# A change to a kernel

A Trainium2 kernel in raw Bass. Each change is traced through the code before it is run; then its result is given, and at the end why.

## The inputs

From the reference program:

~~~python
kernel_name = 'mk_xattn_ffn_d2_seqx_r4_b799e8'
~~~

The reference program's inputs, by name, type and shape:

~~~text
x: float32 [8, 256, 256]
ctx_1024: float32 [8, 256, 256]
mask_BxSxS2_bk1: bool [8, 256, 256]
L0_xattn_Wq: float32 [256, 256]
L0_xattn_bq: float32 [256]
L0_xattn_Wk: float32 [256, 256]
L0_xattn_bk: float32 [256]
L0_xattn_Wv: float32 [256, 256]
L0_xattn_bv: float32 [256]
L0_xattn_Wo: float32 [256, 256]
L0_xattn_bo: float32 [256]
L0_ffn_w_gate: float32 [704, 256]
L0_ffn_w_up: float32 [704, 256]
L0_ffn_w_down: float32 [256, 704]
L1_xattn_W_Q: float32 [256, 1024]
L1_xattn_W_K: float32 [256, 1024]
L1_xattn_W_V: float32 [256, 1024]
L1_xattn_W_O: float32 [1024, 256]
L1_ffn_w1: float32 [256, 1024]
L1_ffn_b1: float32 [1024]
L1_ffn_w2: float32 [1024, 256]
L1_ffn_b2: float32 [256]
~~~

## The kernel

This version passes the check below. Parts that the changes do not touch are left out, as marked.

~~~python
from contextlib import ExitStack
import concourse.bass as bass
from concourse import mybir
F32 = mybir.dt.float32
U8 = mybir.dt.uint8
I32 = mybir.dt.int32
ALU = mybir.AluOpType
ACT = mybir.ActivationFunctionType
AX_X = mybir.AxisListType.X
P = 128
BATCH, SEQ, DM = 8, 256, 256
GROUP = 512
TILES = GROUP // P
GROUPS = BATCH * SEQ // GROUP
KC = DM // P
HEADS = 16
DK0, DK1 = 16, 64
PAD0 = 32
QUADS = HEADS * PAD0 // P
PAIRS = HEADS * DK1 // P
UNITS = HEADS * (GROUP // SEQ)
FF0, FF1 = 704, 1024
FC0 = -(-FF0 // P)
FC1 = FF1 // P
BLOCK = 16
LN_EPS = 1e-5
CLIP = 1e-12
MASKED = -1.0e30
FIX = 1.5 * 2.0 ** 15
STEP = 0.25
KNOT = 1.5 * 2.0 ** 21
DOWN = STEP / 2 - 2.0 ** -9
EXPONENT = 0x7F800000
GRID = 1.5 * 2.0 ** 22
TIES_DOWN = 1.0 + 2.0 ** -21
PRING, TRING = 5, 3
LEAD = 3
GELUS = 5
AHEAD, BEHIND = 2, 2
FINISH_AT = range(8, 8 + 4 * TILES, 4)
VALUES_AT = {1: [(0, 0)], 2: [(0, 1)], TILES: [(1, 0), (1, 1)]}
VALUES_TILES = 2
KEYS_EARLY = 2
HALF_FF = FF0 // 2
PIECE = 384
PIECES_FIRST = 5
WHOLE_AFTER = (1,2,3)
PIECES_FROM, PIECE_EVERY = 4, 5
class Jobs:
    def __init__(self):
        self.turns = [0] * 8
        self.place = {}
    def add(self, key, bank):
        self.place[key] = (bank, self.turns[bank])
        self.turns[bank] += 1
class Pass:
    def __init__(self, jobs, ahead, again, turn):
        self.jobs, self.ahead, self.again, self.turn = jobs, ahead, again, turn
    def count(self, key, done):
        bank, n = self.jobs.place[key]
        return self.turn * self.again[bank] + (self.ahead[bank] + n + done)
def jobs_layer0(with_last_layer):
    jobs = Jobs()
    for m in range(QUADS):
        jobs.add(("k0", m), m)
    if with_last_layer:
        for t in range(TILES):
            jobs.add(("v0", t), 4 + t)
    for c in range(KC):
        jobs.add(("xT0", c), c)
    if with_last_layer:
        jobs_last_hidden(jobs)
    for m in range(QUADS):
        jobs.add(("q0", m), m)
    if with_last_layer:
        jobs_last_out(jobs)
    else:
        for t in range(TILES):
            jobs.add(("v0", t), 4 + t)
    for i in range(UNITS):
        jobs.add(("s0", i), i % 4)
        jobs.add(("t0", i), 4 + i % 2)
    for q in range(QUADS):
        jobs.add(("pv0", q), 6 + q % 2)
    for q in range(QUADS):
        jobs.add(("sum0", q), q)
    for t in range(TILES):
        jobs.add(("o0", t), 4 + t)
    return jobs
def jobs_last_hidden(jobs):
    for c in range(KC):
        jobs.add(("xT3", c), 2 + c)
    for m in range(FC1):
        jobs.add(("f", m), m % 4)
def jobs_last_out(jobs):
    for t in range(TILES):
        jobs.add(("o2", t), 4 + t)
def jobs_weights(weight_jobs):
    jobs = Jobs()
    for n in range(len(weight_jobs)):
        jobs.add(("w", n), n % 8)
    return jobs
def jobs_middle():
    jobs = Jobs()
    for m in range(PAIRS):
        jobs.add(("k1", m), m)
    for c in range(KC):
        jobs.add(("xT1", c), 4 + c)
    for t in range(TILES + 2):
        if t < TILES:
            for n in range(4):
                jobs.add(("gu", t, n), n)
        for tile, n in VALUES_AT.get(t, []):
            jobs.add(("v1", tile, n), n if t >= TILES else 6 + n)
        if t >= 2:
            jobs.add(("d", t - 2), 6 + t % 2)
        if 1 <= t <= TILES:
            for n in range(2):
                jobs.add(("hT", t - 1, n), 4 + n)
    for t in range(VALUES_TILES, TILES):
        for n in range(2):
            jobs.add(("v1", t, n), (2 * t - 2 + n) % 4)
    for c in range(KC):
        jobs.add(("xT2", c), 4 + c)
    for m in range(PAIRS):
        jobs.add(("q1", m), m)
    for i in range(UNITS):
        jobs.add(("s1", i), i % 4)
        jobs.add(("t1", i), 4 + i % 2)
    for p in range(PAIRS):
        jobs.add(("pv1", p), 6 + p % 2)
    for t in range(TILES):
        jobs.add(("o1", t), 4 + t)
    return jobs
def jobs_last_layer():
    jobs = Jobs()
    jobs_last_hidden(jobs)
    jobs_last_out(jobs)
    return jobs
def unit0(i):
    return i // 8, i // 4 % 2, i % 4
def unit1(i):
    return i // 4, i // 2 % 2, i % 2
def xattn_ffn_twice(nc, x, ctxT, mask, wq0, bq0, wk0, bk0, wv0, bv0, wo0, wgate, wup, wdown,
                    wq1, wk1, wv1, wo1, w1, b1, w2, b2, ident, spread, out):
    up_blocks = [(w, r, c) for w in range(2) for r in range(FC0) for c in range(KC)]
    down_blocks = [(2, r, c) for r in range(KC) for c in range(FC0)]
    weight_blocks = up_blocks + down_blocks
    weight_jobs = [weight_blocks[n:n + 4] for n in range(0, len(weight_blocks), 4)]
    opening, weights, middle, crossing, closing = (
        jobs_layer0(False), jobs_weights(weight_jobs), jobs_middle(), jobs_layer0(True), jobs_last_layer())
    nothing = [0] * 8
    before_loop = [a + b for a, b in zip(opening.turns, weights.turns)]
    before_last = [a + b for a, b in zip(before_loop, middle.turns)]
    in_turn = [a + b for a, b in zip(middle.turns, crossing.turns)]
    def opening_pass():
        return Pass(opening, nothing, nothing, 0)
    def weights_pass():
        return Pass(weights, opening.turns, nothing, 0)
    def middle_pass(g):
        return Pass(middle, before_loop, in_turn, g)
    def crossing_pass(g):
        return Pass(crossing, before_last, in_turn, g)
    def closing_pass():
        return Pass(closing, before_last, in_turn, GROUPS - 1)
    with ExitStack() as ctx:
        def sb(name, shape, dt=F32):
            return ctx.enter_context(nc.sbuf_tensor(name, shape, dt))
        def sem(name):
            return ctx.enter_context(nc.semaphore(name))
        bank = [ctx.enter_context(nc.psum_tensor(f"bank{b}", [P, 512], F32)) for b in range(8)]
        wq0_s, wk0_s = sb("wq0_s", [P, KC, QUADS * P]), sb("wk0_s", [P, KC, QUADS * P])
        wv0_s, wo0_s = sb("wv0_s", [P, KC, DM]), sb("wo0_s", [P, QUADS, DM])
        wgu_s = sb("wgu_s", [P, KC, 2, FF0])
        wd_s = sb("wd_s", [P, FC0, DM])
        wq1_s, wk1_s, wv1_s = (sb(n, [P, KC, HEADS * DK1]) for n in ("wq1_s", "wk1_s", "wv1_s"))
        wo1_s = sb("wo1_s", [P, PAIRS, DM])
        w1_s, w2_s = sb("w1_s", [P, KC, FF1]), sb("w2_s", [P, FC1, DM])
        bq0_s, bk0_s, b1_s = sb("bq0_s", [P, QUADS]), sb("bk0_s", [P, QUADS]), sb("b1_s", [P, FC1])
        bv0_s, b2_s = sb("bv0_s", [P, DM]), sb("b2_s", [P, DM])
        ident_s, spread_s = sb("ident_s", [P, P]), sb("spread_s", [P, P])
        holder = sb("holder", [P, 1 + UNITS])
        minus_half = sb("minus_half", [P, TILES])
        gelu_bias = sb("gelu_bias", [P, 3])
        x_s, ctxT_s = sb("x_s", [P, TILES, DM]), sb("ctxT_s", [P, KC, GROUP])
        mask_s, maskbias = sb("mask_s", [P, 4, SEQ // 4], I32), sb("maskbias", [P, 4, SEQ])
        res_a, res_b = sb("res_a", [P, TILES, DM]), sb("res_b", [P, TILES, DM])
        xn, xnT = sb("xn", [P, TILES, DM]), sb("xnT", [P, KC, GROUP])
        ffn_out = sb("ffn_out", [P, TILES, DM])
        stats, moments = sb("stats", [P, TILES, 6]), sb("moments", [P, TILES, 2])
        var_eps, rstd = sb("var_eps", [P, TILES]), sb("rstd", [P, TILES])
        v0 = sb("v0", [P, TILES, HEADS, PAD0])
        big_q, big_k, big_v, big_c = (sb(n, [P, 8, GROUP]) for n in ("big_q", "big_k", "big_v", "big_c"))
        ring = sb("ring", [P, PRING + TRING, 2 * SEQ])
        row_max, row_sum, row_inv = (sb(n, [P, UNITS, 2]) for n in ("row_max", "row_sum", "row_inv"))
        block_max, scale, inv_scale = (sb(n, [P, 3 * PIECE // BLOCK]) for n in ("block_max", "scale", "inv_scale"))
        xn0 = res_a
        k0, q0 = big_k[:, 0:QUADS, :], big_k[:, QUADS:2 * QUADS, :]
        c0raw, c0 = big_c[:, 0:QUADS, :], big_c[:, QUADS:2 * QUADS, :]
        q1, k1, c1 = big_q, big_k, big_c
        v1 = big_v[:, :, :].rearrange("p (t n) c -> p t (n c)", t=TILES)
        hT = big_c[:, 0:FC0, :]
        yT = big_q
        gelu_buf = [big[:, 4 * n:4 * n + 4, :] for big, n in ((big_v, 0), (big_v, 1), (big_c, 0), (big_c, 1), (ring, 0))]
        xn0T = ring[:, 4:4 + KC, :]
        probs = [ring[:, n, :].rearrange("p (a k) -> p a k", a=2) for n in range(PRING)]
        probsT = [ring[:, PRING + n, :].rearrange("p (a q) -> p a q", a=2) for n in range(TRING)]
        flat_ring = ring[:, :, :].rearrange("p n c -> p (n c)")
        fp4_temps = flat_ring[:, 0:1024], flat_ring[:, 1024:2048]
        hid = [flat_ring[:, 2048 + n * FC0 * P:2048 + (n + 1) * FC0 * P] for n in range(2)]
        gate_raw = big_q[:, :, :].rearrange("p a b -> p (a b)")[:, 0:FC0 * DM].rearrange("p (r k) -> p r k", k=DM)
        up_raw = big_q[:, :, :].rearrange("p a b -> p (a b)")[:, FC0 * DM:2 * FC0 * DM].rearrange("p (r k) -> p r k", k=DM)
        down_raw = big_v[:, 0:3, :].rearrange("p a b -> p (a b)").rearrange("p (r k) -> p r k", r=KC)
        weight_pieces = [raw.rearrange("p r k -> p (r k)")[:, n:n + PIECE] for raw in (gate_raw, up_raw) for n in range(0, FC0 * DM, PIECE)]
        weight_pieces += [down_raw[:, r, n * HALF_FF:(n + 1) * HALF_FF] for r in range(KC) for n in range(2)]
        shared_pieces = len(weight_pieces) - len(WHOLE_AFTER)
        def piece(n):
            cols = weight_pieces[n].shape[-1]
            blocks, of = cols // BLOCK, n % 2 * (PIECE // BLOCK)
            return (weight_pieces[n].rearrange("p (b e) -> p b e", e=BLOCK), scale[:, of:of + blocks], inv_scale[:, of:of + blocks],
                    big_v[:, 3 + n % 2, 0:cols], big_v[:, 5 + n % 2, 0:cols])
        keys_loaded, values_loaded, queries_loaded = sem("keys_loaded"), sem("values_loaded"), sem("queries_loaded")
        rest_loaded, gate_loaded, fp4_loaded, l1_loaded = sem("rest_loaded"), sem("gate_loaded"), sem("fp4_loaded"), sem("l1_loaded")
        x_loaded, ctx_loaded, mask_loaded = sem("x_loaded"), sem("ctx_loaded"), sem("mask_loaded")
        stored, out_free = sem("stored"), sem("out_free")
        consts_set, fp4_cleared = sem("consts_set"), sem("fp4_cleared")
        bq0_scaled, wscale, wnormal, wstep, wquant, wwhole = sem("bq0_scaled"), sem("wscale"), sem("wnormal"), sem("wstep"), sem("wquant"), sem("wwhole")
        filled = [sem(f"filled{b}") for b in range(8)]
        drained = [sem(f"drained{b}") for b in range(8)]
        ln_stats, ln_moments, ln_var, ln_rstd, xn_ready = (sem(n) for n in ("ln_stats", "ln_moments", "ln_var", "ln_rstd", "xn_ready"))
        quant = sem("quant")
        max0, inv0, clipped0 = sem("max0"), sem("inv0"), sem("clipped0")
        bias_ready, exp1, inv1, norm1_dve, norm1_pool = (sem(n) for n in ("bias_ready", "exp1", "inv1", "norm1_dve", "norm1_pool"))
        silu_ready, hid_ready = sem("silu_ready"), sem("hid_ready")
        g_knot, g_line, g_low, g_high, g_relu, g_diff, y_ready = (sem(n) for n in ("g_knot", "g_line", "g_low", "g_high", "g_relu", "g_diff", "y_ready"))
        o_bias, o_round, out_ready = sem("o_bias"), sem("o_round"), sem("out_ready")
        def is_filled(at, key):
            return filled[at.jobs.place[key][0]], at.count(key, 1)
        def is_drained(at, key):
            return drained[at.jobs.place[key][0]], at.count(key, 1)
        def psum(at, key):
            return bank[at.jobs.place[key][0]]
        def fill(at, key):
            return filled[at.jobs.place[key][0]]
        def drain(at, key):
            return drained[at.jobs.place[key][0]]
# ... lines 247 to 253 left out
            def load_group(g):
                sp.dma_start(x_s[:], x_d[bass.ds(g, 1)].rearrange("a p t d -> p (a t) d")).then_inc(x_loaded, 16)
            def load_ctx(g):
                src = ctxT_d[bass.ds(g, 1)].rearrange("a p c n -> p (a c) n")
                sp.dma_start(ctxT_s[:], src).then_inc(ctx_loaded, 16)
            def load_mask(g):
                src = mask_d[bass.ds(g, 1)].rearrange("a p m k -> p (a m) k")
                sp.dma_start(mask_s[:], src).then_inc(mask_loaded, 16)
            def store_group(g):
                for t in range(TILES):
                    sp.wait_ge(out_ready, g * TILES + t + 1)
                    dst = out_d[bass.ds(g, 1), t].rearrange("a p d -> p (a d)")
                    sp.dma_start(dst, res_b[:, t, :]).then_inc(stored, 16)
                sp.wait_ge(stored, g * (16 * TILES) + 16 * TILES)
                sp.sem_inc(out_free, 1)
# ... lines 269 to 298 left out
            def ln_power(n):
                pool.wait_ge(ln_var, n + 1)
                pool.tensor_tensor(rstd[:], var_eps[:], minus_half[:], ALU.pow).then_inc(ln_rstd, 1)
            def mask_to_bias():
                pool.tensor_scalar(maskbias[:], mask_s[:].bitcast(U8), MASKED, None, ALU.mult).then_inc(bias_ready, 1)
            def normalize_second_heads(g):
                for i in range(UNITS):
                    if unit1(i)[2] == 1:
                        pool.wait_ge(inv1, g * UNITS + i + 1)
                        for a in range(2):
                            ins = pool.tensor_tensor(probs[i % PRING][:, a, :], probs[i % PRING][:, a, :],
                                                     row_inv[:, i, a:a + 1].to_broadcast([P, SEQ]), ALU.mult)
                        ins.then_inc(norm1_pool, 1)
            def gelu_difference(g, m, buf):
                pool.wait_ge(g_high, g * FC1 + m + 1)
                pool.tensor_tensor(buf[:, 2, :], buf[:, 3, :], buf[:, 2, :], ALU.subtract).then_inc(g_diff, 1)
            def gelu_finish(g, m, buf):
                pool.wait_ge(g_relu, g * FC1 + m + 1)
                pool.wait_ge(g_line, g * (3 * FC1) + 3 * m + 3)
                pool.tensor_tensor(yT[:, m, :], buf[:, 1, :], buf[:, 0, :], ALU.add).then_inc(y_ready, 1)
            def gelu(g):
                for m in range(FC1 + 1):
                    if m < FC1:
                        gelu_difference(g, m, gelu_buf[m % GELUS])
                    if m >= 1:
                        gelu_finish(g, m - 1, gelu_buf[(m - 1) % GELUS])
            def normalize_piece(n):
                src, sc, inv, val, pw = piece(n)
                pool.wait_ge(wscale, 4 * n + 4)
                pool.tensor_tensor(val.rearrange("p (b e) -> p b e", e=BLOCK), src, inv.unsqueeze(2).to_broadcast(list(src.shape)),
                                   ALU.mult).then_inc(wnormal, 1)
            def round_piece(n):
                src, sc, inv, val, pw = piece(n)
                pool.wait_ge(wstep, 2 * n + 2)
                pool.tensor_tensor(val, val, pw, ALU.add).then_inc(wquant, 1)
                pool.wait_ge(wquant, 3 * n + 1)
                pool.tensor_tensor(val, val, pw, ALU.subtract).then_inc(wquant, 1)
                pool.wait_ge(wquant, 3 * n + 2)
                pool.tensor_tensor(src, val.rearrange("p (b e) -> p b e", e=BLOCK), sc.unsqueeze(2).to_broadcast(list(src.shape)),
                                   ALU.mult).then_inc(wquant, 1)
# ... lines 339 to 362 left out
        def _(act):
            def columns_first(w):
                return w.rearrange("(c p) n -> p c n", p=P)
# ... lines 366 to 389 left out
            def evacuate_xT(at, s, dst):
                for c in range(KC):
                    key = (f"xT{s}", c)
                    act.wait_ge(*is_filled(at, key))
                    act.activation(dst[:, c, :], psum(at, key)[:], ACT.Copy).then_inc(drain(at, key), 1)
            def evacuate_probsT(at, s, u):
                key = (f"t{s}", u)
                act.wait_ge(*is_filled(at, key))
                act.activation(probsT[u % TRING][:, :, :].rearrange("p a q -> p (a q)"), psum(at, key)[:], ACT.Copy).then_inc(drain(at, key), 1)
            def hidden(at, m, buf):
                act.wait_ge(*is_filled(at, ("f", m)))
                act.activation(buf[:, 0, :], psum(at, ("f", m))[:], ACT.Identity, bias=b1_s[:, m:m + 1]).then_inc(drain(at, ("f", m)), 1)
            def gelu_ends(g, m, buf):
                act.wait_ge(g_knot, g * (4 * FC1) + 4 * m + 4)
                act.activation(buf[:, 3, :], buf[:, 2, :], ACT.Gelu, bias=gelu_bias[:, 0:1]).then_inc(g_low, 1)
                act.wait_ge(g_low, g * FC1 + m + 1)
                act.activation(buf[:, 2, :], buf[:, 2, :], ACT.Gelu, bias=gelu_bias[:, 1:2]).then_inc(g_high, 1)
            def gelu_above(g, m, buf):
                act.activation(buf[:, 0, :], buf[:, 0, :], ACT.Relu, bias=gelu_bias[:, 2:3]).then_inc(g_relu, 1)
            def layer0_query(at, m):
                act.wait_ge(*is_filled(at, ("q0", m)))
                act.activation(q0[:, m, :], psum(at, ("q0", m))[:], ACT.Identity, bias=bq0_s[:, m:m + 1],
                               scale=float(DK0) ** -0.5).then_inc(drain(at, ("q0", m)), 1)
# ... lines 413 to 425 left out
            def layer0_inputs(at):
                for m in range(QUADS):
                    act.wait_ge(*is_filled(at, ("k0", m)))
                    act.activation(k0[:, m, :], psum(at, ("k0", m))[:], ACT.Identity, bias=bk0_s[:, m:m + 1]).then_inc(drain(at, ("k0", m)), 1)
                evacuate_xT(at, 0, xn0T)
            def layer0_heads(at, units):
                for i in range(UNITS + LEAD + 1):
                    if 0 <= i - LEAD < UNITS:
                        evacuate_probsT(at, 0, i - LEAD)
                    if i < UNITS:
                        act.wait_ge(max0, units + i + 1)
                        for a in range(2):
                            ins = act.activation(probs[i % PRING][:, a, :], psum(at, ("s0", i))[:, a * SEQ:(a + 1) * SEQ], ACT.Exp,
                                                 bias=row_max[:, i, a:a + 1], accum_out=row_sum[:, i, a:a + 1])
                        ins.then_inc(drain(at, ("s0", i)), 1)
                    if i >= 8 + LEAD and (i - LEAD) % 8 == 0:
                        quad = (i - LEAD) // 8 - 1
                        key = ("pv0", quad)
                        act.wait_ge(*is_filled(at, key))
                        act.activation(c0raw[:, quad, :], psum(at, key)[:], ACT.Copy).then_inc(drain(at, key), 1)
            def evacuate_values(at, t, n):
                key = ("v1", t, n)
                act.wait_ge(*is_filled(at, key))
                act.activation(v1[:, t, 512 * n:512 * (n + 1)], psum(at, key)[:], ACT.Copy).then_inc(drain(at, key), 1)
            def layer1_exp(at, i):
                act.wait_ge(*is_drained(at, ("s1", i)))
                for a in range(2):
                    ins = act.activation(probs[i % PRING][:, a, :], probs[i % PRING][:, a, :], ACT.Exp, scale=-1.0,
                                         bias=row_max[:, i, a:a + 1], accum_out=row_sum[:, i, a:a + 1])
                ins.then_inc(exp1, 1)
            def fp4_and_layer1(at, g):
# ... lines 457 to 460 left out
                for t in range(TILES + 1):
                    if t < TILES:
                        for n in range(2):
# ... lines 464 to 466 left out
                            act.activation(hid[t % 2][:, n * HALF_FF:(n + 1) * HALF_FF], psum(at, ("gu", t, n))[:, 0:HALF_FF],
                                           ACT.Silu).then_inc(drain(at, ("gu", t, n)), 1)
                    for tile, n in VALUES_AT.get(t, []):
                        evacuate_values(at, tile, n)
                    if t >= 1:
# ... lines 472 to 480 left out
                for m in range(PAIRS):
                    act.wait_ge(*is_filled(at, ("q1", m)))
                    act.activation(q1[:, m, :], psum(at, ("q1", m))[:], ACT.Copy, scale=float(DK1) ** -0.5).then_inc(drain(at, ("q1", m)), 1)
                    if m >= PAIRS - LEAD:
                        layer1_exp(at, m - (PAIRS - LEAD))
                for i in range(LEAD, UNITS + LEAD + 1):
                    if 0 <= i - LEAD < UNITS:
                        evacuate_probsT(at, 1, i - LEAD)
                    if i < UNITS:
                        layer1_exp(at, i)
                    if i >= 4 + LEAD and (i - LEAD) % 4 == 0:
                        pair = (i - LEAD) // 4 - 1
                        key = ("pv1", pair)
                        act.wait_ge(*is_filled(at, key))
                        act.activation(c1[:, pair, :], psum(at, key)[:], ACT.Copy).then_inc(drain(at, key), 1)
            act.wait_ge(keys_loaded, 16 * 3)
            layer0_inputs(opening_pass())
            act.wait_ge(bq0_scaled, 1)
            for m in range(QUADS):
                layer0_query(opening_pass(), m)
            layer0_heads(opening_pass(), 0)
            evacuate_weights(weights_pass())
            act.wait_ge(rest_loaded, 16 * 4)
# ... lines 504 to 512 left out
        def _(dve):
            def blocks_of(ap, nb):
                return ap.rearrange("p (b e) -> p b e", b=nb)
# ... lines 516 to 556 left out
            def whole_piece(n):
                src = weight_pieces[shared_pieces + n]
                if n == 0:
                    dve.wait_ge(fp4_loaded, 16 * 3)
                quantize(src, src.shape[-1], (ring[:, 0, :], ring[:, 1, :]), wwhole, 10 * n, of=2 * PIECE // BLOCK)
            def step_piece(n):
                src, sc, inv, val, pw = piece(n)
                dve.wait_ge(wnormal, n + 1)
                dve.tensor_scalar(pw.bitcast(I32), val.bitcast(I32), EXPONENT, None, ALU.bitwise_and).then_inc(wstep, 1)
                dve.wait_ge(wstep, 2 * n + 1)
                dve.tensor_scalar(pw, pw, 1.0, GRID, ALU.max, ALU.mult).then_inc(wstep, 1)
# ... lines 568 to 580 left out
            def add_residual(at, name, before, after):
                for t in range(TILES):
                    dve.wait_ge(*is_filled(at, (name, t)))
                    dve.tensor_tensor(after[:, t, :], psum(at, (name, t))[:, 0:DM], before[:, t, :], ALU.add).then_inc(drain(at, (name, t)), 1)
                for t in range(TILES):
                    dve.wait_ge(*is_drained(at, (name, t)))
# ... lines 587 to 611 left out
            def output_bias(at):
                for t in range(TILES):
                    dve.wait_ge(*is_filled(at, ("o2", t)))
                    dve.tensor_tensor(ffn_out[:, t, :], psum(at, ("o2", t))[:, 0:DM], b2_s[:], ALU.add).then_inc(drain(at, ("o2", t)), 1)
            def finish_tile(at, g, t):
                dve.wait_ge(*is_drained(at, ("o2", t)))
                dve.tensor_scalar(ffn_out[:, t, :], ffn_out[:, t, :], FIX, FIX, ALU.add, ALU.subtract).then_inc(o_round, 1)
                dve.wait_ge(o_round, g * TILES + t + 1)
                dve.tensor_tensor(res_b[:, t, :], ffn_out[:, t, :], res_b[:, t, :], ALU.add).then_inc(out_ready, 1)
            def layer0_values(at):
                for t in range(TILES):
                    dve.wait_ge(*is_filled(at, ("v0", t)))
                    dve.tensor_tensor(v0[:, t, :, 0:DK0], psum(at, ("v0", t))[:, 0:DM].rearrange("p (h d) -> p h d", d=DK0),
                                      bv0_s[:].rearrange("p (h d) -> p h d", d=DK0), ALU.add).then_inc(drain(at, ("v0", t)), 1)
            def layer0_heads(at, units, finished_group):
                g = finished_group
                for i in range(UNITS + 1):
                    if i < UNITS:
                        dve.wait_ge(*is_filled(at, ("s0", i)))
                        dve.tensor_reduce(row_max[:, i, :], psum(at, ("s0", i))[:].rearrange("p (a k) -> p a k", a=2), AX_X, ALU.max,
                                          negate=True).then_inc(max0, 1)
                    if i >= 1:
                        u = i - 1
                        dve.wait_ge(*is_drained(at, ("s0", u)))
                        dve.reciprocal(row_inv[:, u, :], row_sum[:, u, :]).then_inc(inv0, 1)
                        dve.wait_ge(inv0, units + u + 1)
                        for a in range(2):
                            ins = dve.tensor_scalar(probs[u % PRING][:, a, :], probs[u % PRING][:, a, :], row_inv[:, u, a:a + 1], CLIP,
                                                    ALU.mult, ALU.max)
                        ins.then_inc(clipped0, 1)
                    if i == 1:
                        if g is None:
                            dve.wait_ge(values_loaded, 16 * 2)
                            layer0_values(at)
                        else:
                            output_bias(at)
                    if g is None:
                        if i >= PIECES_FROM:
                            n, part = PIECES_FIRST + (i - PIECES_FROM) // PIECE_EVERY, (i - PIECES_FROM) % PIECE_EVERY
                            if part == 0 and n < shared_pieces:
                                scale_piece(n)
                            if part == PIECE_EVERY // 2 and n <= shared_pieces:
                                step_piece(n - 1)
                    elif i in FINISH_AT:
                        finish_tile(at, g, FINISH_AT.index(i))
                for q in range(QUADS):
                    dve.wait_ge(*is_filled(at, ("sum0", q)))
                    dve.scalar_tensor_tensor(c0[:, q, :], psum(at, ("sum0", q))[:], 2.0, c0raw[:, q, :], ALU.subtract, ALU.mult,
                                             reverse0=True).then_inc(drain(at, ("sum0", q)), 1)
                add_residual(at, "o0", x_s, res_a)
# ... lines 662 to 724 left out
            for n in range(PIECES_FIRST):
# ... lines 726 to 728 left out
                if n in WHOLE_AFTER:
                    whole_piece(WHOLE_AFTER.index(n))
            layer0_heads(opening_pass(), 0, None)
            dve.wait_ge(rest_loaded, 16 * 4)
            with dve.Fori(0, GROUPS - 1) as g:
# ... lines 734 to 747 left out
        def _(pe):
            def wait_free(at, key):
                value = at.count(key, 0)
                if not (isinstance(value, int) and value == 0):
                    pe.wait_ge(drained[at.jobs.place[key][0]], value)
            def product(at, key, dst, pairs):
                wait_free(at, key)
                for n, (lhsT, rhs) in enumerate(pairs):
                    ins = pe.matmul(dst, lhsT, rhs, start=(n == 0), stop=(n == len(pairs) - 1))
                ins.then_inc(fill(at, key), 1)
            def transpose_xn(at, s, src):
                for c in range(KC):
                    key = (f"xT{s}", c)
                    wait_free(at, key)
                    for t in range(TILES):
                        ins = pe.transpose(psum(at, key)[:, t * P:(t + 1) * P], src[:, t, c * P:(c + 1) * P], ident_s[:])
                    ins.then_inc(fill(at, key), 1)
            def transpose_probs(at, key, u):
                wait_free(at, key)
                for a in range(2):
                    for c in range(2):
                        ins = pe.transpose(psum(at, key)[:, c * SEQ + a * P:c * SEQ + (a + 1) * P],
                                           probs[u % PRING][:, a, c * P:(c + 1) * P], ident_s[:])
                ins.then_inc(fill(at, key), 1)
            def transpose_weights(at):
                pe.wait_ge(wwhole, 10 * len(WHOLE_AFTER))
                pe.wait_ge(wquant, 3 * shared_pieces)
                for n, blocks in enumerate(weight_jobs):
                    key = ("w", n)
                    wait_free(at, key)
                    for j, (w, r, c) in enumerate(blocks):
                        raw = (gate_raw, up_raw, down_raw)[w]
                        ins = pe.transpose(psum(at, key)[:, j * P:(j + 1) * P], raw[:, r, c * P:(c + 1) * P], ident_s[:])
                    ins.then_inc(fill(at, key), 1)
            def last_hidden(at):
                transpose_xn(at, 3, xn)
                for c in range(KC):
                    pe.wait_ge(*is_drained(at, ("xT3", c)))
                for m in range(FC1):
                    product(at, ("f", m), psum(at, ("f", m))[:], [(w1_s[:, c, m * P:(m + 1) * P], xnT[:, c, :]) for c in range(KC)])
            def last_out(at, g, chunks):
                if chunks[0] == 0:
                    for t in range(TILES):
                        wait_free(at, ("o2", t))
                for m in chunks:
                    pe.wait_ge(y_ready, g * FC1 + m + 1)
                    for t in range(TILES):
                        key = ("o2", t)
                        ins = pe.matmul(psum(at, key)[:, 0:DM], yT[:, m, t * P:(t + 1) * P], w2_s[:, m, :], start=(m == 0), stop=(m == FC1 - 1))
                        if m == FC1 - 1:
                            ins.then_inc(fill(at, key), 1)
            def layer0_keys(at, quads):
                for m in quads:
                    product(at, ("k0", m), psum(at, ("k0", m))[:], [(wk0_s[:, c, m * P:(m + 1) * P], ctxT_s[:, c, :]) for c in range(KC)])
            def layer0_values(at, t):
                product(at, ("v0", t), psum(at, ("v0", t))[:, 0:DM],
                        [(ctxT_s[:, c, t * P:(t + 1) * P], wv0_s[:, c, :]) for c in range(KC)])
            def layer0_queries(at):
                for c in range(KC):
                    pe.wait_ge(*is_drained(at, ("xT0", c)))
                for m in range(QUADS):
                    product(at, ("q0", m), psum(at, ("q0", m))[:], [(wq0_s[:, c, m * P:(m + 1) * P], xn0T[:, c, :]) for c in range(KC)])
            def layer0_scores(at, i):
                if i == 0:
                    for m in range(QUADS):
                        pe.wait_ge(*is_drained(at, ("q0", m)))
                    for m in range(QUADS):
                        pe.wait_ge(*is_drained(at, ("k0", m)))
                quad, b, j = unit0(i)
                key, rows = ("s0", i), slice(PAD0 * j, PAD0 * (j + 1))
                wait_free(at, key)
                for a in range(2):
                    ins = pe.matmul(psum(at, key)[:, a * SEQ:(a + 1) * SEQ], q0[rows, quad, b * SEQ + a * P:b * SEQ + (a + 1) * P],
                                    k0[rows, quad, b * SEQ:(b + 1) * SEQ], start=True, stop=True)
                ins.then_inc(fill(at, key), 1)
            def layer0_heads(at, group):
                for t in range(TILES):
                    pe.wait_ge(*is_drained(at, ("v0", t)))
                for i in range(LEAD, UNITS + LEAD + 1):
                    if i < UNITS:
                        layer0_scores(at, i)
                    if 0 <= i - LEAD < UNITS:
                        u = i - LEAD
                        pe.wait_ge(clipped0, group * UNITS + u + 1)
                        transpose_probs(at, ("t0", u), u)
                    if i > LEAD:
                        u = i - LEAD - 1
                        quad, b, j = unit0(u)
                        key = ("pv0", quad)
                        if u % 8 == 0:
                            wait_free(at, key)
                        pe.wait_ge(*is_drained(at, ("t0", u)))
                        for c in range(2):
                            ins = pe.matmul(psum(at, key)[PAD0 * j:PAD0 * (j + 1), b * SEQ:(b + 1) * SEQ], v0[:, 2 * b + c, 4 * quad + j, :],
                                            probsT[u % TRING][:, c, :], start=(c == 0), stop=(c == 1))
                        if u % 8 == 7:
                            ins.then_inc(fill(at, key), 1)
                for q in range(QUADS):
                    pe.wait_ge(*is_drained(at, ("pv0", q)))
                    product(at, ("sum0", q), psum(at, ("sum0", q))[:], [(spread_s[:], c0raw[:, q, :])])
                for q in range(QUADS):
                    pe.wait_ge(*is_drained(at, ("sum0", q)))
                for t in range(TILES):
                    product(at, ("o0", t), psum(at, ("o0", t))[:, 0:DM], [(c0[:, q, t * P:(t + 1) * P], wo0_s[:, q, :]) for q in range(QUADS)])
            def values(at, t, n):
                product(at, ("v1", t, n), psum(at, ("v1", t, n))[:],
                        [(ctxT_s[:, c, t * P:(t + 1) * P], wv1_s[:, c, 512 * n:512 * (n + 1)]) for c in range(KC)])
            def layer1_scores(at, i):
                pair, b, j = unit1(i)
                if i < LEAD:
                    pe.wait_ge(*is_drained(at, ("q1", pair)))
                key, rows = ("s1", i), slice(DK1 * j, DK1 * (j + 1))
                wait_free(at, key)
                for a in range(2):
                    ins = pe.matmul(psum(at, key)[:, a * SEQ:(a + 1) * SEQ], q1[rows, pair, b * SEQ + a * P:b * SEQ + (a + 1) * P],
                                    k1[rows, pair, b * SEQ:(b + 1) * SEQ], start=True, stop=True)
                ins.then_inc(fill(at, key), 1)
            def fp4_and_layer1(at, g, next_at):
                for m in range(PAIRS):
                    product(at, ("k1", m), psum(at, ("k1", m))[:], [(wk1_s[:, c, m * P:(m + 1) * P], ctxT_s[:, c, :]) for c in range(KC)])
                per_group = 10 * (1 + TILES)
                pe.wait_ge(quant, g * per_group + 10)
                transpose_xn(at, 1, xn)
                for c in range(KC):
                    pe.wait_ge(*is_drained(at, ("xT1", c)))
                for t in range(TILES + 2):
                    if t < TILES:
                        for n in range(4):
                            key = ("gu", t, n)
                            product(at, key, psum(at, key)[:, 0:HALF_FF],
                                    [(xnT[:, c, t * P:(t + 1) * P], wgu_s[:, c, n // 2, n % 2 * HALF_FF:(n % 2 + 1) * HALF_FF]) for c in range(KC)])
                    for tile, n in VALUES_AT.get(t, []):
                        values(at, tile, n)
                    if t >= 2:
                        u = t - 2
                        for n in range(2):
                            pe.wait_ge(*is_drained(at, ("hT", u, n)))
                        product(at, ("d", u), psum(at, ("d", u))[:, 0:DM], [(hT[:, c, u * P:(u + 1) * P], wd_s[:, c, :]) for c in range(FC0)])
                    if 1 <= t <= TILES:
                        u = t - 1
                        pe.wait_ge(quant, g * per_group + 10 * (u + 2))
                        for n in range(2):
                            key = ("hT", u, n)
                            wait_free(at, key)
                            for j in range((4, FC0 - 4)[n]):
                                c = 4 * n + j
                                ins = pe.transpose(psum(at, key)[:, j * P:(j + 1) * P], hid[u % 2][:, c * P:(c + 1) * P], ident_s[:])
                            ins.then_inc(fill(at, key), 1)
                for t in range(VALUES_TILES, TILES):
                    for n in range(2):
                        values(at, t, n)
                pe.wait_ge(xn_ready, g * (4 * TILES) + 3 * TILES)
                transpose_xn(at, 2, xn)
                for c in range(KC):
                    pe.wait_ge(*is_drained(at, ("xT2", c)))
                for m in range(PAIRS):
                    product(at, ("q1", m), psum(at, ("q1", m))[:], [(wq1_s[:, c, m * P:(m + 1) * P], xnT[:, c, :]) for c in range(KC)])
                    if m >= PAIRS - LEAD:
                        layer1_scores(at, m - (PAIRS - LEAD))
                for m in range(PAIRS):
                    pe.wait_ge(*is_drained(at, ("q1", m)))
                for i in range(LEAD, UNITS + LEAD + 1):
                    if i < UNITS:
                        layer1_scores(at, i)
                    if 0 <= i - LEAD < UNITS:
                        u = i - LEAD
                        if unit1(u)[2] == 0:
                            pe.wait_ge(norm1_dve, g * (UNITS // 2) + u // 2 + 1)
                        else:
                            pe.wait_ge(norm1_pool, g * (UNITS // 2) + u // 2 + 1)
                        transpose_probs(at, ("t1", u), u)
                    if i > LEAD:
                        u = i - LEAD - 1
                        pair, b, j = unit1(u)
                        key = ("pv1", pair)
                        if u % 4 == 0:
                            wait_free(at, key)
                        pe.wait_ge(*is_drained(at, ("t1", u)))
                        head = 2 * pair + j
                        for c in range(2):
                            ins = pe.matmul(psum(at, key)[DK1 * j:DK1 * (j + 1), b * SEQ:(b + 1) * SEQ],
                                            v1[:, 2 * b + c, DK1 * head:DK1 * (head + 1)], probsT[u % TRING][:, c, :],
                                            start=(c == 0), stop=(c == 1))
                        if u % 4 == 3:
                            ins.then_inc(fill(at, key), 1)
                    if next_at is not None and UNITS < i <= UNITS + KEYS_EARLY:
                        if i == UNITS + 1:
                            pe.wait_ge(ctx_loaded, g * 16 + 32)
                        layer0_keys(next_at, [i - UNITS - 1])
                for p in range(PAIRS - 2, PAIRS):
                    pe.wait_ge(*is_drained(at, ("pv1", p)))
                for t in range(TILES):
                    product(at, ("o1", t), psum(at, ("o1", t))[:, 0:DM], [(c1[:, p, t * P:(t + 1) * P], wo1_s[:, p, :]) for p in range(PAIRS)])
            pe.wait_ge(keys_loaded, 16 * 3)
            pe.wait_ge(ctx_loaded, 16)
            layer0_keys(opening_pass(), range(QUADS))
            pe.wait_ge(queries_loaded, 16 * 2)
            pe.wait_ge(xn_ready, TILES)
            transpose_xn(opening_pass(), 0, xn0)
            layer0_queries(opening_pass())
            pe.wait_ge(values_loaded, 16 * 2)
            for t in range(TILES):
                if t < LEAD:
                    layer0_scores(opening_pass(), t)
                layer0_values(opening_pass(), t)
            pe.wait_ge(rest_loaded, 16 * 4)
            layer0_heads(opening_pass(), 0)
            transpose_weights(weights_pass())
            pe.wait_ge(l1_loaded, 16 * 6)
            with pe.Fori(0, GROUPS - 1) as g:
                fp4_and_layer1(middle_pass(g), g, crossing_pass(g))
                layer0_keys(crossing_pass(g), range(KEYS_EARLY, QUADS))
                for t in range(TILES):
                    layer0_values(crossing_pass(g), t)
                pe.wait_ge(xn_ready, g * (4 * TILES) + 4 * TILES)
                transpose_xn(crossing_pass(g), 0, xn0)
                pe.wait_ge(xn_ready, g * (4 * TILES) + 5 * TILES)
                last_hidden(crossing_pass(g))
                layer0_queries(crossing_pass(g))
                last_out(crossing_pass(g), g, range(FC1 - 1))
                for i in range(LEAD):
                    layer0_scores(crossing_pass(g), i)
                last_out(crossing_pass(g), g, range(FC1 - 1, FC1))
                layer0_heads(crossing_pass(g), g + 1)
            last = GROUPS - 1
            fp4_and_layer1(middle_pass(last), last, None)
            pe.wait_ge(xn_ready, last * (4 * TILES) + 4 * TILES)
            last_hidden(closing_pass())
            last_out(closing_pass(), last, range(FC1))
def kernel(**inputs):
    import numpy as np
    import concourse.bacc as bacc
    from concourse.bass_utils import run_bass_kernel_spmd
    given = {k: np.asarray(v) for k, v in inputs.items()}
    def head_columns(w):
        padded = np.zeros((w.shape[0], HEADS, PAD0), w.dtype)
        padded[:, :, 0:DK0] = w.reshape(w.shape[0], HEADS, DK0)
        return padded.reshape(w.shape[0], HEADS * PAD0)
    def as_columns(b):
        return b.reshape(-1, P).T
    out_rows = head_columns(given["L0_xattn_Wo"]).T.copy()
    out_rows[DK0] = given["L0_xattn_bo"]
    lane = np.arange(P)
    arrays = {
        "x": given["x"].reshape(BATCH * SEQ, DM),
        "ctxT": given["ctx_1024"].reshape(BATCH * SEQ, DM).T,
        "mask": np.ascontiguousarray(given["mask_BxSxS2_bk1"]).view(np.int32),
        "wq0": head_columns(given["L0_xattn_Wq"].T),
        "bq0": as_columns(head_columns(given["L0_xattn_bq"][None, :])[0]),
        "wk0": head_columns(given["L0_xattn_Wk"].T),
        "bk0": as_columns(head_columns(given["L0_xattn_bk"][None, :])[0]),
        "wv0": given["L0_xattn_Wv"].T,
        "bv0": given["L0_xattn_bv"],
        "wo0": out_rows,
        "wgate": given["L0_ffn_w_gate"],
        "wup": given["L0_ffn_w_up"],
        "wdown": given["L0_ffn_w_down"],
        "wq1": given["L1_xattn_W_Q"],
        "wk1": given["L1_xattn_W_K"],
        "wv1": given["L1_xattn_W_V"],
        "wo1": given["L1_xattn_W_O"],
        "w1": given["L1_ffn_w1"],
        "b1": as_columns(given["L1_ffn_b1"]),
        "w2": given["L1_ffn_w2"],
        "b2": given["L1_ffn_b2"],
        "ident": np.eye(P, dtype=np.float32),
        "spread": (lane[:, None] == lane[None, :] // PAD0 * PAD0 + DK0).astype(np.float32),
    }
    nc = bacc.Bacc("TRN2", target_bir_lowering=False, num_devices=1)
    args = {}
    for name, a in arrays.items():
        arrays[name] = np.ascontiguousarray(a)
        args[name] = nc.dram_tensor(name, a.shape, mybir.dt.from_np(a.dtype), kind="ExternalInput").ap()
    args["out"] = nc.dram_tensor("out", (BATCH * SEQ, DM), F32, kind="ExternalOutput").ap()
    xattn_ffn_twice(nc, **args)
    result = run_bass_kernel_spmd(nc, [arrays], core_ids=[0])
    return result.results[0]["out"].reshape(BATCH, SEQ, DM)
~~~

## The check

Each version is built for the chip and then run in the instruction-level simulator with its race detector on. The run must end, and the outputs must be finite and agree with the reference within bounds. A version can fail by a data race, a semaphore race, a deadlock, NaN or inf, wrong values, a read of memory that it has not written, or a refusal by the build. The simulator fills memory that was never written with NaN and refuses most reads of bytes that still belong to an earlier tile. The race detector takes semaphore waits and drains, with what follows from them, as order. Queue order serves between TensorE's matmuls and transposes, except in the row-tile case below; on another engine it does not order a compute instruction's write after an earlier compute instruction's read, whatever the distance. It also counts as data races, when nothing orders them, two engines on one PSUM bank and 32-partition quadrant, reads included; two matmuls from different row tiles of one tiling mode into one bank and quadrant; and two Pool instructions in which different Q7 cores both read or both write the same 16 partitions, the cores being counted from each operand's start partition. A wait on an engine's compute instruction covers its earlier compute instructions. Most reads of SBUF or PSUM bytes last written under another tensor's name are refused, padding included.

## Change 1, to the kernel above

~~~diff
--- before.py
+++ after.py
@@ -38,7 +38,7 @@
 GELUS = 5
 AHEAD, BEHIND = 2, 2
 FINISH_AT = range(8, 8 + 4 * TILES, 4)
-VALUES_AT = {1: [(0, 0)], 2: [(0, 1)], TILES: [(1, 0), (1, 1)]}
+VALUES_AT = {1: [(0, 0)], 2: [(0, 1)], TILES: [(1, 0)], TILES + 1: [(1, 1)]}
 VALUES_TILES = 2
 KEYS_EARLY = 2
 HALF_FF = FF0 // 2
~~~

### Trace

1. One hunk, one line. `VALUES_AT` becomes `{1: [(0, 0)], 2: [(0, 1)], TILES: [(1, 0)], TILES + 1: [(1, 1)]}`. With TILES = 4, job ("v1", 1, 1) moves from key 4 to key 5. The table is read in `jobs_middle`, in the ACT `fp4_and_layer1` and in the PE `fp4_and_layer1`. It touches bank 1, `filled[1]`, `drained[1]` and `v1[:, 1, 512:1024]`. No shape or tensor changes.

2. Job table. `for t in range(TILES + 2)` visits t = 0..5. At t = 4 it adds ("v1", 1, 0) to bank 0 by `n if t >= TILES else 6 + n`. At t = 4 it then adds ("d", 2) on bank 6 and ("hT", 3, n) on banks 4 and 5. At t = 5 it adds ("v1", 1, 1) on bank 1, then ("d", 3) on bank 7. Bank 1 gets no job between gu(3,1) and v1(1,1), so the bank's sequence is the same as before the change.

3. Numbers for bank 1. UNITS = 32. Opening: k0, xT0, q0, eight s0 units (i % 4 == 1) and sum0 give 12. Weights: 24 + 12 = 36 blocks, 9 jobs, of which n = 1 lands on bank 1, giving 13. Middle: k1 with m = 1 has index 13, gu(0..3, 1) have 14 to 17, v1(1,1) has 18. Then `(2 * t - 2 + n) % 4` places v1(2,0), v1(2,1), v1(3,0), v1(3,1) on banks 2, 3, 0, 1, so v1(3,1) has index 19.

4. PE side. Its loop is `for t in range(TILES + 2)`, so t = 5 is visited and `values(at, 1, 1)` is issued. In group 0 `wait_free` asks `drained[1] >= 18`. The drains are k1 and the four gu tiles on top of the first 13, and the Silu line `.then_inc(drain(at, ("gu", t, n)), 1)` gives gu(3,1). Is there a bank conflict with the late write? No: the wait on 18 covers the Silu read of gu(3,1). The operands `ctxT_s` and `wv1_s` are the same slices, in the group whose context is loaded. The matmul fills bank 1 and raises `filled[1]` to 19.

5. ACT side. Who evacuates v1(1,1)? The printed loop is `for t in range(TILES + 1)`, hence t = 0..4, and inside it `for tile, n in VALUES_AT.get(t, []): evacuate_values(at, tile, n)`. Trips: t = 1 evacuates (0,0), t = 2 evacuates (0,1), t = 3 nothing, t = 4 evacuates (1,0). There is no t = 5 trip, so key TILES + 1 is never looked up here. The increment `.then_inc(drain(at, key), 1)` for (1,1) is therefore not emitted.

6. Could the left-out ACT lines after `if t >= 1:` supply it? They are unchanged by the diff. In the preceding version (1,1) was evacuated at t = 4 by the printed call, so a second evacuation in the hidden lines would have raised `drained[1]` one above the job counts. The counting in `Pass.count` assigns exactly one drain per job. The hidden text need not be guessed further: it cannot hold a drain of (1,1) through the table, because that loop stops at 4.

7. Consequence for PE. After t = 5 comes `for t in range(VALUES_TILES, TILES)`. v1(2,0), v1(2,1) and v1(3,0) use banks 2, 3 and 0, whose prior jobs are gu(3,2), gu(3,3) and v1(1,0), all with drains. Then v1(3,1) calls `wait_free`: `pe.wait_ge(drained[1], 19)`. Available increments are the first 18 only. The next drain on bank 1 is that of v1(3,1) itself, which needs `filled[1] >= 20`, and PE issues that fill only after this wait. PE stops here in group 0.

8. Do other engines release it? DVE waits on later fills, such as q1, s1 and o1 results, that come from PE after v1(3,1). ACT waits on later PE work. Neither increments `drained[1]` without new PE output. SP's first `out_ready` of the group depends on PE as well. The cycle is closed.

9. Other effects. `v1[:, 1, 512:1024]` would stay unwritten and be read by pv1, but those matmuls lie behind the stuck wait. The `d` and `hT` waits are untouched, and bank 7 for d(3) keeps its place. No illegal operand appears. No unordered access appears before the stop: the last bank 1 write is ordered by step 4.

10. Weighing: the missing evacuation is certain on every schedule and stops PE in the first middle pass, ahead of any read of unwritten `v1`. The forecast is a hang on `drained[1]`, stuck at 18 against 19.

Verdict before the run: it deadlocks (chance of passing: 2 in 100).

### Result

The version deadlocked.

~~~text
DeadlockException: Deadlock detected!
simulate(): machine quiescent with 18 timeline(s) still parked — deadlock:
  Core 0: PE waits for ACT, ACT waits for PE.
  The program has branches, so an instruction said to be still to come may never run.
  Core 0: PE is stuck at I-5020 (Matmult, kernel.py:756): drained1 (Sem129) is 18 and must be >= 19. ACT I-780 (Activation, kernel.py:459) adds 1 on each pass of its loop, and ACT is stuck in that loop at I-882; 45 more instructions would add to it.
  Core 0: ACT is stuck at I-882 (Activation, kernel.py:394): filled4 (Sem124) is 25 and must be >= 26. PE I-4799 (Matmult, kernel.py:756) adds 1 on each pass of its loop, and PE is
~~~

## Trying a fix

Step 5 found the missing evacuation of v1(1,1). The message's `drained1` at 18 against 19 is v1(3,1) asking for that drain; ACT's `filled4` at 25 against 26 is xT2(0), which PE issues later. The message is cut after that.

~~~diff
--- before.py
+++ after.py
@@ -467,5 +467,5 @@
                             act.activation(hid[t % 2][:, n * HALF_FF:(n + 1) * HALF_FF], psum(at, ("gu", t, n))[:, 0:HALF_FF],
                                            ACT.Silu).then_inc(drain(at, ("gu", t, n)), 1)
-                    for tile, n in VALUES_AT.get(t, []):
+                    for tile, n in VALUES_AT.get(t, []) + (VALUES_AT.get(TILES + 1, []) if t == TILES else []):
                         evacuate_values(at, tile, n)
                     if t >= 1:
~~~

ACT's last trip, t = 4, now evacuates v1(1,0) and v1(1,1), supplying drain 19, while PE keeps the late matmul. The new risk is ACT waiting for v1(1,1) before it evacuates hT(3). PE issues `values(at, 1, 1)` before d(3) waits on those hT drains, and d(2) needs only hT(2), evacuated at t = 3. No cycle follows, and the counts match the job table. Left-out lines leave a small doubt. Chance of passing: 94 in 100.

The patched version passed the check.

The run confirms that one more evacuation on trip t = 4 ends the hang; the patched version was not run on a chip. The patch cures the fault and keeps PE's late `values(at, 1, 1)`. It gives up ACT going on to later work before that tile is filled. ACT's loop could instead run to `TILES + 2`, with its `if t >= 1:` bounded by `TILES`; that form was not run, and the body of that `if` is left out.

"d(2) needs only hT(2)" is false: `product` also calls `wait_free` on bank 6. That ACT evacuates hT(2) at t = 3, and hT(3) after v1(1,1), rests on left-out lines.

## Why change 1 failed

The deciding rule comes from the code: `jobs_middle` counts every job of `VALUES_AT`, and each counted job needs its drain. Before the change both jobs stood under the key `TILES`, a trip that all three loops make.

A chip would hang too, because an unsatisfiable semaphore wait is what the Trainium skill's page on debugging hangs lists first among kernel-level causes.

The trace in hindsight. The forecast was right, and for the real cause. Step 5 decided it by comparing the ACT loop bound with the new key, and step 7 gave the exact wait. One detail of step 8 is false: it names q1 among the fills that DVE waits on, but in the printed code ACT waits for q1 and evacuates it. The conclusion of the step stands. The counts of step 3 recompute to 12, 13, 18 and 19. Step 6 reasoned about left-out ACT lines; the value of `drained1` in the message confirms that no hidden drain exists. Step 8 left open where ACT waits. Bank 4's fills place it at xT2: 18 in the opening, 1 each for the weights, k1 and xT1, and 4 for hT make 25, and the next is xT2 with c = 0. The read of `v1[:, 1, 512:1024]` in step 9 is not reached here, and the patched version evacuates that tile. Steps 9 and 10 call it unwritten, which is too strong: it is `big_v[:, 3, :]`, and `normalize_piece` has already written up to 384 of its columns as `val`, so those would hold stale values.

To carry over. When a schedule table shared by several engines gets a new key, check that every loop that looks it up reaches that key, in particular the one that evacuates the bank, and recount the next wait on that bank.
